# A change to a kernel

A Trainium2 kernel in raw Bass. Each change is traced through the code before it is run; then its result is given, and at the end why.

## The inputs

The reference program's inputs, by name, type and shape:

~~~text
x: float32 [32, 64, 256]
ctx_1024: float32 [32, 64, 128]
fside_BxSx2_0: float32 [32, 64, 2]
L0_xattn_Wq: float32 [256, 256]
L0_xattn_Wkv: float32 [128, 512]
L0_xattn_Wout: float32 [256, 256]
L0_xattn_bout: float32 [256]
L0_ffn_W1: float32 [1024, 256]
L0_ffn_b1: float32 [1024]
L0_ffn_W2: float32 [256, 1024]
L0_ffn_b2: float32 [256]
L0_ffn_s_act1: float32 [1]
L0_ffn_s_act2: float32 [1]
~~~

## The kernel

This version passes the check below. Parts that the changes do not touch are left out, as marked.

~~~python
import numpy as np
BATCH, SEQ, DIM, CTX = 32, 64, 256, 128
HEADS = 32
HD = DIM // HEADS
FFN = 1024
TOK = BATCH * SEQ
P = 128
TILES = TOK // P
GROUPS = 4
HG = HEADS // GROUPS
WIDE = 512
WT = WIDE // P
NWIDE = TOK // WIDE
CHUNK = 256
NCHUNK = TOK // CHUNK
KD = DIM // P
FT = FFN // P
HP = HEADS // 2
VC = HD + 1
AVN = 2 * 2 * VC
def _build(nc, t):
    import concourse.bass as bass
    from concourse import mybir
    f32, f16, bf16 = mybir.dt.float32, mybir.dt.float16, mybir.dt.bfloat16
    ALU = mybir.AluOpType
    ACT = mybir.ActivationFunctionType
    AX = mybir.AxisListType
    ReduceOp = bass.bass_isa.ReduceOp
    EPS = 1e-5
    ROUND = 1.5 * 2.0 ** 23
    SMIN, SMAX = -8.0, 7.0
    UMAX = 15.0
    QOFF = 128.0
    I32 = 2.0 ** 31
    FREQ = (1.0, float(np.float32(10000.0) ** np.float32(-0.5)))
    TWO_PI_HI = 6.28125
    TWO_PI_LO = float(2 * np.pi - 6.28125)
    PI_IN = 3.1415925
    SM_SCALE = float(1.0 / np.sqrt(HD).astype(np.float32))
    def sb(name, shape, dt=f32):
        return nc.alloc_sbuf_tensor(name, shape, dt)
    def sem(name):
        return nc.alloc_semaphore(name)
# ... lines 44 to 48 left out
    xln_or_v = sb("xln_or_v", [P, 2 * HP * AVN])
# ... lines 50 to 68 left out
    bout = sb("bout", [1, DIM])
    boutp = sb("boutp", [1, 3, DIM], bf16)
    bout_rows = sb("bout_rows", [3, DIM], bf16)
# ... lines 72 to 92 left out
    qk = sb("qk", [P, 2, 2 * GROUPS, HG, CHUNK], f16)
# ... lines 94 to 105 left out
    p32 = ctx_or_p32[:, :].rearrange("p (g n) -> p g n", g=GROUPS)
    p_hi, p_lo = (proj_or_probs[:, i * TOK:(i + 1) * TOK].bitcast(f16).rearrange("p (b n) -> p b n", b=2)
                  for i in range(2))
    vmov = xln_or_v[:, :].bitcast(f16).rearrange("p (b u n) -> p b u n", b=2, u=2)
    rden = sb("rden", [P, 2 * HP])
    on = trigT_or_o[:, 0:DIM].rearrange("p (s h d) -> p s h d", h=HP, s=2)
# ... lines 112 to 119 left out
    outt = prod_or_out[:, :].rearrange("p (b n d) -> p b n d", b=2, n=WT)
# ... lines 121 to 132 left out
    qk_scr = nc.dram_tensor("qk_scr", [2 * GROUPS, HG, 16, TOK], f16).ap()
    ksw_scr = nc.dram_tensor("ksw_scr", [GROUPS, P, TOK], f16).ap()
    ps = nc.alloc_psum_tensor("ps", [P, 8, 512], f32)
    ld_ctx0, ld_wk, ld_wq = sem("ld_ctx0"), sem("ld_wk"), sem("ld_wq")
    ld_pos, ld_ctx, ld_x0, ld_x, ld_wv, ld_misc, ld_wf = (
        sem("ld_" + n) for n in ("pos", "ctx", "x0", "x", "wv", "misc", "wf"))
    ld_id = sem("ld_id")
    dch, dch2 = sem("dve_chain"), sem("pool_chain")
    bn_ok, ag_ok = sem("bn_ok"), sem("ag_ok")
    rs_ok, xqa_ok, xqb_ok = sem("rs_ok"), sem("xqa_ok"), sem("xqb_ok")
    trig_arg, trig_ok, trigT_ps, trigT_sb, tab_ps, tab_sb = (
        sem(n) for n in ("trig_arg", "trig_ok", "trigT_ps", "trigT_sb", "tab_ps", "tab_sb"))
    v_ps, vhi_ok, vlo_ok = sem("v_ps"), sem("vhi_ok"), sem("vlo_ok")
    consts_ok = sem("consts_ok")
    var_ok, rstd_ok, nmr_ok, xln_ok, xT_ps, xT_sb = (
        sem(n) for n in ("var_ok", "rstd_ok", "nmr_ok", "xln_ok", "xT_ps", "xT_sb"))
# ... lines 149 to 152 left out
    scr_ok = [sem(f"scr{n}_ok") for n in range(NWIDE)]
    zeros_ok = sem("zeros_ok")
    ld_max = [sem("ld_max0"), sem("ld_max1")]
    ld_main = [sem("ld_main0"), sem("ld_main1")]
    s_ps, s_red = sem("s_ps"), sem("s_red")
    m_ps, m_sb, m_row = sem("m_ps"), sem("m_sb"), sem("m_row")
    st_ps, exp_ok, plo_ok = sem("st_ps"), sem("exp_ok"), sem("plo_ok")
    vm_ok = sem("vm_ok")
    av_ps, on_ok, rd_ok = sem("av_ps"), sem("on_ok"), sem("rd_ok")
    ot_ps, ot_sb = sem("ot_ps"), sem("ot_sb")
    wo_ps, x1_ok = sem("wo_ps"), sem("x1_ok")
    bout_ok, ld_bout, ld_rows = sem("bout_ok"), sem("ld_bout"), sem("ld_rows")
    wm_ok, wma_ok, isw_ok, wr_ok, wu_ok, wq_ok, bu_ok = (
        sem(n) for n in ("wm_ok", "wma_ok", "isw_ok", "wr_ok", "wu_ok", "wq_ok", "bu_ok"))
# ... lines 167 to 169 left out
        sem(n) for n in ("var2_ok", "rstd2_ok", "xq_ok", "xqT_ps", "xqT_sb"))
    h_ps, h_sb, h_ok, y_ps, y_ok = (sem(n) for n in ("h_ps", "h_sb", "h_ok", "y_ps", "y_ok"))
    out_ok = [sem("out0_ok"), sem("out1_ok")]
    x_tiles = t["x"].rearrange("(n p) d -> p n d", p=P)
    out_tiles = t["out"].rearrange("(n p) d -> p n d", p=P)
    ds = bass.ds
    LD_MISC = 16 * 5
    STORES = 16 * 4
    MAX_LOADS, MAIN_LOADS = 16 * (HG + 1), 16 * (HG + 2)
    TAIL = TILES // 4
    TABLE_BANKS = (6, 7, 2, 3)
    PARTS2 = ((0, TILES - WT), (TILES - WT, TILES))
    def lagged(it, j, lag):
        if j >= lag:
            return None if isinstance(it, int) and it == TAIL else (it, j - lag)
        return None if isinstance(it, int) and it == 0 else (it - 1, j - lag + 4)
    with nc.Block() as block:
        @block.sync
        def _(sp):
# ... lines 189 to 191 left out
            sp.dma_start(wk[:, :], t["wk"]).then_inc(ld_wk, 16)
            sp.dma_start(x_sb[:, WT:TILES, :], x_tiles[:, WT:TILES, :]).then_inc(ld_x, 16)
            sp.dma_start(wq[:, :, :], t["wq"].rearrange("(k p) n -> p k n", p=P)).then_inc(ld_wq, 16)
            sp.dma_start(ctxT[:, WIDE:TOK], t["ctxT"][:, WIDE:TOK]).then_inc(ld_ctx, 16)
            sp.dma_start(w2f.rearrange("p (k n) -> p k n", k=FT),
                         t["w2"].rearrange("(k p) n -> p k n", p=P)).then_inc(ld_w2, 16)
            sp.dma_start(bout[:, :], t["bout"].rearrange("(a n) -> a n", a=1)).then_inc(ld_bout, 16)
            sp.dma_start(wo[:, :, :], t["wo"].rearrange("e p n -> p e n")).then_inc(ld_misc, 16)
            sp.dma_start(b1[:, :], t["b1"]).then_inc(ld_misc, 16)
# ... lines 201 to 204 left out
            def store_scratch(n):
                tok = slice(n * WIDE, (n + 1) * WIDE)
                for w in (1, 0):
                    sp.wait_ge(hi_ok[w], n + 1)
                    sp.wait_ge(lo_ok[w], n + 1)
                    sp.dma_start(qk_scr[w * GROUPS:(w + 1) * GROUPS].rearrange("g h (i x) t -> (g h i) x t", x=4)[:, :, tok],
                                 hl[n][w].rearrange("p e a t -> p (e a) t")).then_inc(scr_ok[n], 16)
                    if w:
                        for a in range(2):
                            sp.dma_start(ksw_scr.rearrange("g (r e a) t -> (g r) e a t", e=2, a=2)[:, :, 1 - a, tok],
                                         hl[n][1][:, :, a, :]).then_inc(scr_ok[n], 16)
            q_scr, k_scr = qk_scr[0:GROUPS], qk_scr[GROUPS:]
            def load_max_operands(tok0, b):
                tk = ds(tok0, CHUNK)
                for h in range(HG):
                    sp.dma_start(qk[16 * h:16 * h + 16, b, GROUPS:, h, :],
                                 k_scr[:, h].rearrange("g r t -> r g t")[:, :, tk]).then_inc(ld_max[b], 16)
                sp.dma_start(qst[:, b, :, :], q_scr.rearrange("g h r t -> (h r) g t")[:, :, tk]
                             ).then_inc(ld_max[b], 16)
            def load_main_operands(tok0, b):
                tk = ds(tok0, CHUNK)
                for h in range(HG):
                    sp.dma_start(qk[16 * h:16 * h + 16, b, 0:GROUPS, h, :],
                                 q_scr[:, h].rearrange("g r t -> r g t")[:, :, tk]).then_inc(ld_main[b], 16)
                sp.dma_start(kst[:, b, :, :], k_scr.rearrange("g h r t -> (h r) g t")[:, :, tk]
                             ).then_inc(ld_main[b], 16)
                sp.dma_start(ksw[:, b, :, :], ksw_scr.rearrange("g r t -> r g t")[:, :, tk]
                             ).then_inc(ld_main[b], 16)
            sp.wait_ge(bout_ok, 3)
            for i in range(3):
                sp.dma_start(bout_rows[i:i + 1, :], boutp[0:1, i, :]).then_inc(ld_rows, 16)
            store_scratch(0)
            store_scratch(1)
            sp.wait_ge(scr_ok[0], STORES)
            sp.wait_ge(zeros_ok, 4)
            load_max_operands(0, 0)
            sp.wait_ge(scr_ok[1], STORES)
            load_main_operands(0, 0)
            store_scratch(2)
            sp.wait_ge(prod_half, 4 * NWIDE)
            sp.dma_start(w1f.rearrange("p (k n) -> p k n", k=KD),
                         t["w1"].rearrange("(k p) n -> p k n", p=P)).then_inc(ld_wf, 16)
            store_scratch(3)
            def max_row(it, j):
                sp.wait_ge(m_sb, 4 * it + j + 1)
                sp.dma_start(mgrp[0:P:32, j % 2, :, :], mrow[:, j % 2, :]).then_inc(m_row, 16)
            def loads(it, last):
                max_row(it, 0)
                if isinstance(it, int) and it == 0:
                    load_max_operands(CHUNK, 1)
                load_main_operands(it * 4 * P + CHUNK, 1)
                max_row(it, 1)
                if not last:
                    load_max_operands(it * 4 * P + 2 * CHUNK, 0)
                max_row(it, 2)
                if not last:
                    load_main_operands(it * 4 * P + 2 * CHUNK, 0)
                max_row(it, 3)
                if not last:
                    load_max_operands(it * 4 * P + 3 * CHUNK, 1)
# ... lines 265 to 268 left out
                loads(it, False)
            loads(NCHUNK // 2 - 1, True)
            sp.wait_ge(r2_ok, 3)
            for i in range(3):
                sp.dma_start(r2rows[i:i + 1, :], r2p[0:1, i, :]).then_inc(r2_ld, 16)
            for n in range(NWIDE):
                sp.wait_ge(y_ok, 2 * (n + 1))
                sp.dma_start(out_tiles[:, n * WT:(n + 1) * WT, :], outt[:, n % 2, :, :]).then_inc(out_ok[n % 2], 16)
            for o in out_ok:
                sp.wait_ge(o, 16 * NWIDE // 2)
        @block.gpsimd
        def _(pool):
            pool.memset(mhalf[:, :], -0.5).then_inc(consts_ok, 1)
            pool.memset(neg128[:, :], -QOFF).then_inc(consts_ok, 1)
            pool.memset(ones3[:, :], 1.0).then_inc(consts_ok, 1)
            pool.memset(rnd[:, 0:1], ROUND).then_inc(consts_ok, 1)
            pool.memset(rnd[:, 1:2], -ROUND).then_inc(consts_ok, 1)
            pool.memset(ones[:, :], 1.0).then_inc(zeros_ok, 1)
            pool.memset(qk[:, 0, 0:GROUPS, :, :].bitcast(f32), 0.0).then_inc(zeros_ok, 1)
            def rstd1(part, first, last):
                pool.wait_ge(var_ok, part + 1)
                nc.gpsimd.tensor_tensor(rstd[:, first:last], ve[:, first:last], mhalf[:, first:last],
                                        ALU.pow).then_inc(rstd_ok, 1)
            def max_of_weights(i, count):
                pool.wait_ge(wm_ok, count)
                pool.wait_ge(rstd_ok, 2)
                nc.gpsimd.partition_all_reduce(wmaxa[:, i:i + 1], wmax[:, i:i + 1], P, ReduceOp.absmax
                                               ).then_inc(wma_ok, 1)
                pool.wait_ge(wma_ok, count)
            def rotate(n):
                for o, w in enumerate((1, 0)):
                    for h, op in enumerate((ALU.subtract, ALU.add)):
                        pool.wait_ge(prod_half, 4 * n + 2 * o + h + 1)
                        nc.gpsimd.tensor_tensor(rot[w][:, h * WIDE:(h + 1) * WIDE], prod[:, 2 * h, :],
                                                prod[:, 2 * h + 1, :], op).then_inc(rot_half, 1)
                pool.wait_ge(hi_ok[0], n + 1)
                nc.gpsimd.tensor_tensor(hl[n][0][:, :, 1, :], rot[0].rearrange("p (e t) -> p e t", e=2),
                                        hl[n][0][:, :, 0, :], ALU.subtract).then_inc(lo_ok[0], 1)
            pool.wait_ge(consts_ok, 5)
            rstd1(0, 0, WT)
            pool.memset(qk[:, 0, GROUPS:, :, :].bitcast(f32), 0.0).then_inc(zeros_ok, 1)
            pool.memset(qk[:, 1, :, :, :].bitcast(f32), 0.0).then_inc(zeros_ok, 1)
            rstd1(1, WT, TILES)
            max_of_weights(1, 1)
            for n in range(NWIDE - 1):
                rotate(n)
            pool.wait_ge(xT_ps, KD * NWIDE)
            pool.memset(xln_or_v[:, :], 0.0).then_inc(dch2, 1)
            rotate(3)
            pool.wait_ge(dch2, 1)
            pool.wait_ge(lo_ok[0], NWIDE)
            for b in range(2):
                v = vmov[64 * b:64 * b + 64, :, 0, :].rearrange("p u (h s e c) -> p u h s e c", s=2, e=2, c=VC)
                for u in range(2):
                    pool.memset(v[:, u, :, b, :, HD], 1.0).then_inc(dch2, 1)
            pool.wait_ge(dch2, 5)
            def low_part(it, ph):
                for g in range(GROUPS):
                    pool.wait_ge(exp_ok, GROUPS * (4 * it + ph) + g + 1)
                    cols = slice(512 * g, 512 * g + 512)
                    nc.gpsimd.tensor_tensor(p_lo[:, ph % 2, cols], p32[:, g, :], p_hi[:, ph % 2, cols],
                                            ALU.subtract).then_inc(plo_ok, 1)
            low_part(0, 0)
            low_part(0, 1)
            pool.wait_ge(plo_ok, 2 * GROUPS)
            max_of_weights(0, 2)
            low_part(0, 2)
# ... lines 336 to 338 left out
            def rstd2(part):
                first, last = PARTS2[part]
                pool.wait_ge(var2_ok, part + 1)
                nc.gpsimd.tensor_tensor(rstd[:, first:last], ve[:, first:last], mhalf[:, first:last],
                                        ALU.pow).then_inc(rstd2_ok, 1)
# ... lines 344 to 347 left out
        def _(act):
            act.dma_start(ident[:, :], t["ident"]).then_inc(ld_id, 16)
            act.dma_start(sel[:, :], t["sel"]).then_inc(ld_id, 16)
            act.dma_start(wv[:, :], t["wv"]).then_inc(ld_wv, 16)
            act.wait_ge(consts_ok, 5)
            act.wait_ge(trig_arg, 1)
            nc.scalar.activation(trig[:, :], y8[:, :], ACT.Sin).then_inc(trig_ok, 1)
            def v_high(r):
                act.wait_ge(v_ps, r + 1)
                nc.scalar.activation(v_hi[:, r * WT:(r + 1) * WT, :].rearrange("p n d -> p (n d)"),
                                     ps[:, 6:8, :].rearrange("p b n -> p (b n)"), ACT.Copy).then_inc(vhi_ok, 1)
            def xT_copy(n):
                for k in range(KD):
                    act.wait_ge(xT_ps, KD * n + k + 1)
                    nc.scalar.activation(xT[:, k, ds(n * WIDE, WIDE)], ps[:, k, :], ACT.Copy).then_inc(xT_sb, 1)
            def norm1(n):
                if isinstance(n, int) and n < 2:
                    act.wait_ge(nmr_ok, n + 1)
                if not (isinstance(n, int) and n == 0):
                    act.wait_ge(xT_ps, KD * n)
                for i in range(WT):
                    ins = nc.scalar.activation(
                        xln[:, i, :], x_sb[:, ds(n * WT + i, 1), :].rearrange("p o d -> p (o d)"), ACT.Identity,
                        scale=rstd[:, ds(n * WT + i, 1)], bias=nmr[:, ds(n * WT + i, 1)])
                ins.then_inc(xln_ok, 1)
            def high_part(n, w):
                act.wait_ge(rot_half, 4 * n + 4 - 2 * w)
                if n == NWIDE - 1:
                    act.wait_ge(scr_ok[0], STORES)
                nc.scalar.activation(hl[n][w][:, :, 0, :], rot[w].rearrange("p (e t) -> p e t", e=2),
                                     ACT.Copy).then_inc(hi_ok[w], 1)
            norm1(0)
            xT_copy(0)
            act.wait_ge(trigT_ps, 1)
            nc.scalar.activation(trigT[:, :], ps[0:24, 2:4, :].bitcast(bf16).rearrange("p b n -> p (b n)"),
                                 ACT.Copy).then_inc(trigT_sb, 1)
            for i in range(8):
                act.wait_ge(tab_ps, i + 1)
                nc.scalar.activation(cs[:, i // 4, (i % 4) * WIDE:(i % 4 + 1) * WIDE],
                                     ps[:, TABLE_BANKS[i % 4], :], ACT.Copy).then_inc(tab_sb, 1)
            norm1(1)
            v_high(0)
# ... lines 390 to 398 left out
            def weight_round():
                act.wait_ge(isw_ok, 1)
                nc.scalar.activation(w2f[:, :], w2f[:, :], ACT.Identity, scale=ISW[:, 1:2], bias=rnd[:, 0:1]
                                     ).then_inc(wr_ok, 1)
                act.wait_ge(wr_ok, 1)
                for w in range(2):
                    act.wait_ge(lo_ok[w], NWIDE)
                nc.scalar.activation(w2q.rearrange("p k n -> p (k n)"), w2f[:, :], ACT.Identity,
                                     bias=rnd[:, 1:2]).then_inc(wu_ok, 1)
            def exps(it, ph, gs):
                p = 4 * it + ph
                for g in gs:
                    act.wait_ge(st_ps, GROUPS * p + g + 1)
                    if not (isinstance(it, int) and p < 1):
                        act.wait_ge(plo_ok, GROUPS * (p - 1) + g + 1)
                    if isinstance(it, int) and p == 0 and g == 0:
                        act.wait_ge(scr_ok[2], STORES)
                    if not (isinstance(it, int) and p < 2):
                        act.wait_ge(av_ps, 2 * (p - 1))
                    src = ps[:, 2 + g % 2, :]
                    nc.scalar.activation(p32[:, g, :], src, ACT.Exp, scale=SM_SCALE)
                    nc.scalar.activation(p_hi[:, ph % 2, 512 * g:512 * g + 512], src, ACT.Exp,
                                         scale=SM_SCALE).then_inc(exp_ok, 1)
            def v_copy(it, j):
                if isinstance(it, int) and 4 * it + j < 1:
                    act.wait_ge(dch2, 5)
                    act.wait_ge(vlo_ok, NWIDE)
                if not (isinstance(it, int) and 4 * it + j < 2):
                    act.wait_ge(av_ps, 2 * (4 * it + j - 1))
                for b in range(2):
                    for part, v in ((0, v_hi), (1, v_lo)):
                        dst = vmov[64 * b:64 * b + 64, j % 2, part, :].rearrange(
                            "p (h s e c) -> p h s e c", s=2, e=2, c=VC)[:, :, b, :, 0:HD]
                        src = v[64 * b:64 * b + 64, ds(it * 4 + j, 1), :].rearrange(
                            "p o (h e c) -> p (o h) e c", e=2, c=HD)
                        last = nc.scalar.activation(dst, src, ACT.Copy)
                last.then_inc(vm_ok, 1)
            def max_copy(it, ph):
                p = 4 * it + ph
                act.wait_ge(m_ps, p + 1)
                if not (isinstance(it, int) and p < 2):
                    act.wait_ge(m_row, 16 * (p - 1))
                nc.scalar.activation(mrow[:, ph % 2, :], ps[0:HEADS, 6, 256:384], ACT.Copy).then_inc(m_sb, 1)
            def oT_copy(it, ph):
                p = 4 * it + ph
                act.wait_ge(ot_ps, p + 1)
                if not (isinstance(it, int) and p < 1):
                    act.wait_ge(wo_ps, p)
                nc.scalar.activation(oT.rearrange("p e s q -> p s e q"),
                                     ps[:, 6, 0:256].rearrange("p (s e q) -> p s e q", s=2, e=2),
                                     ACT.Copy).then_inc(ot_sb, 1)
            def step(it, j):
                l, m, tail = lagged(it, j, 1), lagged(it, j, 3), isinstance(it, int) and it == TAIL
                if l:
                    v_copy(*l)
                    exps(*l, (0, 1))
                if m:
                    oT_copy(*m)
                if l:
                    exps(*l, (2,))
                if not tail:
                    max_copy(it, j)
                if l:
                    exps(*l, (3,))
                if isinstance(it, int) and it == 0:
                    if j == 0:
                        weight_round()
            for j in range(4):
                step(0, j)
            with act.Fori(1, TAIL) as it:
                for j in range(4):
                    step(it, j)
            def xqT_copy(n):
                act.wait_ge(xqT_ps, n + 1)
                if n > 1:
                    act.wait_ge(h_ps, FT * (n - 1))
                nc.scalar.activation(xqT[n % 2][:, :, :].rearrange("p k t -> p (k t)"), ps[:, 0, :].bitcast(bf16),
                                     ACT.Copy).then_inc(xqT_sb, 1)
            def hidden(n):
                for f in range(FT):
                    act.wait_ge(h_ps, FT * n + f + 1)
                    if f == 0 and n > 1:
                        act.wait_ge(y_ps, 2 * (n - 1))
                    nc.scalar.activation(hq[n % 2][:, f, :], ps[:, 1 + f % 4, :], ACT.Identity, scale=UA[:, 0:1],
                                         bias=b1u[:, f:f + 1]).then_inc(h_sb, 1)
                    if f == 5 and n and n + 1 < NWIDE:
                        xqT_copy(n + 1)
# ... lines 486 to 495 left out
        def _(dve):
            V = nc.vector
            chain = [0]
            def link(ins):
                chain[0] += 1
                ins.then_inc(dch, 1)
                dve.wait_ge(dch, chain[0])
# ... lines 503 to 515 left out
            def row_stats(tile):
                V.bn_stats(bnst[:, ds(tile, 1), :].rearrange("p o s -> p (o s)"),
                           x_sb[:, ds(tile, 1), :].rearrange("p o d -> p (o d)")).then_inc(bn_ok, 1)
            def variance(part, first, last, rows, done):
                dve.wait_ge(bn_ok, rows)
                b, m, v = bnst[:, first:last, :], mv[:, first:last, :], ve[:, first:last]
                V.tensor_tensor(m[:, :, 1], b[:, :, 1], b[:, :, 4], ALU.subtract)
                V.tensor_tensor(m[:, :, 0], b[:, :, 1], b[:, :, 4], ALU.add)
                V.scalar_tensor_tensor(out=v, in0=b[:, :, 2], scalar=EPS * DIM, in1=b[:, :, 5],
                                       op0=ALU.add, op1=ALU.add).then_inc(ag_ok, 1)
                dve.wait_ge(ag_ok, 2 * part + 1)
                V.tensor_tensor(m[:, :, 1], m[:, :, 1], m[:, :, 1], ALU.mult)
                V.tensor_scalar(m[:, :, 0], m[:, :, 0], 0.5, None, ALU.mult)
                V.tensor_scalar(v, v, 1.0 / DIM, None, ALU.mult).then_inc(ag_ok, 1)
                dve.wait_ge(ag_ok, 2 * part + 2)
                V.scalar_tensor_tensor(out=v, in0=m[:, :, 1], scalar=0.25, in1=v,
                                       op0=ALU.mult, op1=ALU.add).then_inc(done, 1)
            def three_parts(row, parts, done):
                for i in range(3):
                    V.tensor_copy(parts[:, i, :], row).then_inc(done, 1)
                    dve.wait_ge(done, i + 1)
                    if i < 2:
                        link(V.tensor_tensor(row, row, parts[:, i, :], ALU.subtract))
            def mean_over_deviation(part, first, last):
                dve.wait_ge(rstd_ok, part + 1)
                V.scalar_tensor_tensor(out=nmr[:, first:last], in0=mv[:, first:last, 0], scalar=-1.0,
                                       in1=rstd[:, first:last], op0=ALU.mult, op1=ALU.mult).then_inc(nmr_ok, 1)
            def v_low(r):
                dve.wait_ge(vhi_ok, r + 1)
                V.tensor_tensor(v_lo[:, r * WT:(r + 1) * WT, :].rearrange("p n d -> p (n d)"),
                                ps[:, 6:8, :].rearrange("p b n -> p (b n)"),
                                v_hi[:, r * WT:(r + 1) * WT, :].rearrange("p n d -> p (n d)"),
                                ALU.subtract).then_inc(vlo_ok, 1)
            def k_low(n):
                dve.wait_ge(hi_ok[1], n + 1)
                V.tensor_tensor(hl[n][1][:, :, 1, :], rot[1].rearrange("p (e t) -> p e t", e=2),
                                hl[n][1][:, :, 0, :], ALU.subtract).then_inc(lo_ok[1], 1)
            def weight_max(i):
                dve.wait_ge((ld_wf, ld_w2)[i], 16)
                V.tensor_reduce(wmax[:, i:i + 1], (w1f, w2f[:, :])[i], AX.X, ALU.max,
                                apply_absolute_value=True).then_inc(wm_ok, 1)
            def weight_scale(i):
                dve.wait_ge(wma_ok, 2 - i)
                link(V.tensor_scalar(SW[:, i:i + 1], wmaxa[:, i:i + 1], 1.0 / SMAX, None, ALU.mult))
                V.reciprocal(ISW[:, i:i + 1], SW[:, i:i + 1]).then_inc(isw_ok, 1)
# ... lines 561 to 573 left out
            def weight_round():
                link(V.tensor_scalar(w1f, w1f, ISW[:, 0:1], ROUND, ALU.mult, ALU.add))
                V.tensor_scalar(w1q.rearrange("p k n -> p (k n)"), w1f, ROUND, SMIN, ALU.subtract, ALU.max
                                ).then_inc(wu_ok, 1)
            def weight_clip(i):
                dve.wait_ge(wu_ok, 2 - i)
                q = (w1q, w2q)[i].rearrange("p k n -> p (k n)")
                V.tensor_scalar(q, q, SMIN, SMAX, ALU.max, ALU.min).then_inc(wq_ok, 1)
            def products(n, w):
                o = 1 - w
                if True:
                    dve.wait_ge(proj_ps[w], n + 1)
                    for h in range(2):
                        if not (isinstance(n, int) and n == 0 and o == 0):
                            dve.wait_ge(rot_half, 4 * n + 2 * o + h - 1)
                        for eo, trg in ((0, h), (1, 1 - h)):
                            ins = V.tensor_tensor(prod[:, 2 * h + eo, :], ps[:, 2 + 2 * w + eo, :],
                                                  cs[:, trg, ds(n * WIDE, WIDE)], ALU.mult)
                        ins.then_inc(prod_half, 1)
# ... lines 593 to 606 left out
            V.tensor_copy(ident16[:, :], ident[:, :]).then_inc(consts_ok, 1)
            dve.wait_ge(ld_x, 16)
            with dve.Fori(1, NWIDE) as n:
                for i in range(WT):
                    row_stats(n * WT + i)
            variance(1, WT, TILES, TILES, var_ok)
            mean_over_deviation(1, WT, TILES)
            weight_max(1)
            dve.wait_ge(ld_bout, 16)
            three_parts(bout[:, :], boutp, bout_ok)
            dve.wait_ge(tab_sb, 8)
            for n in range(NWIDE):
                products(n, 1)
                v_low(n)
                products(n, 0)
                k_low(n)
                if n == 0:
                    weight_scale(1)
            def reduces(it, ph, gs):
                p = 4 * it + ph
                for g in gs:
                    dve.wait_ge(s_ps, GROUPS * p + g + 1)
                    V.tensor_reduce(nmax[:, ph % 2, HG * g:HG * g + HG],
                                    ps[:, g % 2, :].rearrange("p (h k) -> p h k", k=SEQ), AX.X, ALU.max,
                                    negate=True).then_inc(s_red, 1)
# ... lines 632 to 651 left out
            def residual(it, ph):
                p = 4 * it + ph
                dve.wait_ge(wo_ps, p + 1)
                xt = x_sb[:, ds(p, 1), :].rearrange("p o d -> p (o d)")
                V.tensor_tensor(xt, ps[:, 7, 0:DIM], xt, ALU.add).then_inc(x1_ok, 1)
            def step(it, j):
                tail = isinstance(it, int) and it == TAIL
                if (m := lagged(it, j, 3)):
                    normalise(*m)
                if tail and j == 1:
                    norm2_factors(0)
                    norm2(0)
                if not tail:
                    reduces(it, j, (0, 1))
                if (l := lagged(it, j, 4)):
                    residual(*l)
                if not tail:
                    reduces(it, j, (2, 3))
                if isinstance(it, int) and it == 0:
                    if j == 1:
                        weight_max(0)
                    if j == 2:
                        weight_clip(1)
                    if j == 3:
                        weight_scale(0)
                        biases()
                if (m := lagged(it, j, 4)):
                    dve.wait_ge(x1_ok, 4 * m[0] + m[1] + 1)
                    row_stats(4 * m[0] + m[1])
                if isinstance(it, int) and it == TAIL:
                    after_tail_step(j)
            def norm2_factors(part):
                first, last = PARTS2[part]
                dve.wait_ge(rstd2_ok, part + 1)
                V.tensor_scalar(rs[:, first:last], rstd[:, first:last], IS12[:, 0:1], None, ALU.mult).then_inc(rs_ok, 1)
            def norm2(n):
                dve.wait_ge(rs_ok, 1 if n < NWIDE - 1 else 2)
                for i in range(WT):
                    tl = n * WT + i
                    ins = V.tensor_scalar(xq[:, i, :], x_sb[:, tl, :], mv[:, tl, 0:1], rs[:, tl:tl + 1],
                                          ALU.subtract, ALU.mult)
                ins.then_inc(xqa_ok, 1)
                if n:
                    dve.wait_ge(xqT_ps, n)
                dve.wait_ge(xqa_ok, n + 1)
                V.tensor_scalar(xq16[:, :, :], xq[:, :, :], ROUND, ROUND, ALU.add, ALU.subtract).then_inc(xqb_ok, 1)
                dve.wait_ge(xqb_ok, n + 1)
                V.tensor_scalar(xq16[:, :, :], xq16[:, :, :], SMIN, SMAX, ALU.max, ALU.min).then_inc(xq_ok, 1)
            def clip_hidden(n, fs):
                for f in fs:
                    dve.wait_ge(h_sb, FT * n + f + 2)
                    h = hq[n % 2][:, f:f + 2, :]
                    V.tensor_scalar(h, h, QOFF, QOFF + UMAX, ALU.max, ALU.min).then_inc(h_ok, 1)
            def finish(n, b):
                dve.wait_ge(y_ps, 2 * n + b + 1)
                if b == 0 and n > 1:
                    dve.wait_ge(out_ok[n % 2], 16 * (n // 2))
                V.scalar_tensor_tensor(
                    out=outt[:, n % 2, 2 * b:2 * b + 2, :].rearrange("p n d -> p (n d)"),
                    in0=ps[:, 5 + b, :], scalar=C12[:, 1:2],
                    in1=x_sb[:, n * WT + 2 * b:n * WT + 2 * b + 2, :].rearrange("p n d -> p (n d)"),
                    op0=ALU.mult, op1=ALU.add).then_inc(y_ok, 1)
            def constant_row():
                dve.wait_ge(r2_ps, 1)
                V.tensor_tensor(r2[:, :], ps[0:1, 1, 0:DIM], b2i[:, :], ALU.add).then_inc(r2_read, 1)
# ... lines 717 to 748 left out
        def _(pe):
            T = nc.tensor
            def v_round(r):
                if r:
                    pe.wait_ge(vhi_ok, r)
                    pe.wait_ge(vlo_ok, r)
                for i in range(WT):
                    tl = r * WT + i
                    ins = T.matmul(ps[:, 6 + i // 2, (i % 2) * DIM:(i % 2 + 1) * DIM],
                                   ctxT[:, tl * P:(tl + 1) * P], wv[:, :], start=True, stop=True)
                ins.then_inc(v_ps, 1)
            def x_transposes(n):
                pe.wait_ge(xln_ok, n + 1)
                if not (isinstance(n, int) and n == 0):
                    pe.wait_ge(xT_sb, KD * n)
                for k in range(KD):
                    for i in range(WT):
                        ins = T.transpose(ps[:, k, i * P:(i + 1) * P], xln[:, i, k * P:(k + 1) * P], ident[:, :])
                    ins.then_inc(xT_ps, 1)
            def project_k(n):
                if n:
                    pe.wait_ge(prod_half, 4 * n - 2)
                for eo in range(2):
                    ins = T.matmul(ps[:, 4 + eo, :], wk[:, eo * P:(eo + 1) * P],
                                   ctxT[:, n * WIDE:(n + 1) * WIDE], start=True, stop=True)
                ins.then_inc(proj_ps[1], 1)
            def project_q(n):
                if n:
                    pe.wait_ge(prod_half, 4 * n)
                pe.wait_ge(xT_sb, KD * (n + 1))
                for eo in range(2):
                    for k in range(KD):
                        ins = T.matmul(ps[:, 2 + eo, :], wq[:, k, eo * P:(eo + 1) * P],
                                       xT[:, k, n * WIDE:(n + 1) * WIDE], start=(k == 0), stop=(k == KD - 1))
                ins.then_inc(proj_ps[0], 1)
# ... lines 784 to 788 left out
            pe.wait_ge(trig_ok, 2)
            pe.wait_ge(consts_ok, 7)
            for i in range(TILES):
                ins = T.transpose(ps[0:24, 2 + i // 8, :].bitcast(bf16)[:, (i % 8) * P:(i % 8 + 1) * P],
                                  trig3[:, i, :], ident16[:, :])
            ins.then_inc(trigT_ps, 1)
            pe.wait_ge(trigT_sb, 1)
            for i in range(8):
                if i >= 4:
                    pe.wait_ge(tab_sb, i - 3)
                T.matmul(ps[:, TABLE_BANKS[i % 4], :], sel16[:, (i // 4) * P:(i // 4 + 1) * P],
                         trigT[:, (i % 4) * WIDE:(i % 4 + 1) * WIDE], start=True, stop=True).then_inc(tab_ps, 1)
            pe.wait_ge(ld_wv, 16)
            pe.wait_ge(tab_sb, 6)
            v_round(0)
            pe.wait_ge(ld_wq, 16)
            pe.wait_ge(tab_sb, 8)
            project_q(0)
            pe.wait_ge(ld_ctx, 16)
            for n in range(1, NWIDE):
                project_k(n)
                x_transposes(n)
                v_round(n)
                project_q(n)
            def max_logits(it, ph, gs):
                p, b = 4 * it + ph, ph // 2
                if gs[0] == 0:
                    pe.wait_ge(ld_max[b], MAX_LOADS * (it + 1))
                for g in gs:
                    if not (isinstance(it, int) and GROUPS * p + g < 2):
                        pe.wait_ge(s_red, GROUPS * p + g - 1)
                    for s in range(2):
                        c = (ph % 2) * P + s * SEQ
                        ins = T.matmul(ps[64 * s:64 * s + 64, g % 2, :], qst[:, b, g, c:c + SEQ],
                                       qk[:, b, GROUPS + g, :, c:c + SEQ], start=True, stop=True)
                    ins.then_inc(s_ps, 1)
            def logits(it, ph, gs):
                p, b = 4 * it + ph, ph // 2
                if gs[0] == 0:
                    pe.wait_ge(ld_main[b], MAIN_LOADS * (it + 1))
                for g in gs:
                    if not (isinstance(it, int) and GROUPS * p + g < 2):
                        pe.wait_ge(exp_ok, GROUPS * p + g - 1)
                    for st, mo in ((kst, qk), (ksw, qk)):
                        for s in range(2):
                            c = (ph % 2) * P + s * SEQ
                            T.matmul(ps[64 * s:64 * s + 64, 2 + g % 2, :], st[:, b, g, c:c + SEQ],
                                     mo[:, b, g, :, c:c + SEQ], start=(st is kst), stop=False)
                if gs[0] == 0:
                    pe.wait_ge(m_row, 16 * (p + 1))
                for g in gs:
                    R = slice(32 * g, 32 * g + 1)
                    for s in range(2):
                        ins = T.matmul(ps[64 * s:64 * s + 64, 2 + g % 2, :], ones[R, :],
                                       mgrp[R, ph % 2, :, s * SEQ:s * SEQ + SEQ], start=False, stop=True)
                    ins.then_inc(st_ps, 1)
            def max_transpose(it, ph):
                p = 4 * it + ph
                pe.wait_ge(s_red, GROUPS * (p + 1))
                if not (isinstance(it, int) and p < 3):
                    pe.wait_ge(ot_sb, p - 2)
                T.transpose(ps[0:HEADS, 6, 256:384], nmax[:, ph % 2, :], ident[:, :]).then_inc(m_ps, 1)
            def attend(it, ph, half):
                p = 4 * it + ph
                if half == 0:
                    pe.wait_ge(vm_ok, p + 1)
                    if not (isinstance(it, int) and p < 1):
                        pe.wait_ge(on_ok, p)
                pe.wait_ge(plo_ok, GROUPS * p + 2 * half + 2)
                for hp in range(HP // 2 * half, HP // 2 * (half + 1)):
                    out = ps[:, 4 + hp // 8, (hp % 8) * AVN:(hp % 8 + 1) * AVN]
                    for i, (pr, part) in enumerate(((p_hi, 0), (p_hi, 1), (p_lo, 0))):
                        ins = T.matmul(out, pr[:, ph % 2, hp * P:(hp + 1) * P],
                                       vmov[:, ph % 2, part, hp * AVN:(hp + 1) * AVN],
                                       start=(i == 0), stop=(i == 2))
                    if hp % 8 == 7:
                        ins.then_inc(av_ps, 1)
            def o_transposes(it, ph, copied):
                p = 4 * it + ph
                pe.wait_ge(on_ok, p + 1)
                pe.wait_ge(m_sb, copied)
                if not (isinstance(it, int) and p < 1):
                    pe.wait_ge(ot_sb, p)
                for s in range(2):
                    ins = T.transpose(ps[:, 6, s * P:(s + 1) * P], on[:, s, :, :].rearrange("p h d -> p (h d)"), ident[:, :])
                ins.then_inc(ot_ps, 1)
            def out_project(it, ph):
                p = 4 * it + ph
                pe.wait_ge(ot_sb, p + 1)
                if isinstance(it, int) and p == 0:
                    pe.wait_ge(ld_misc, LD_MISC)
                    pe.wait_ge(ld_rows, 48)
                if not (isinstance(it, int) and p < 1):
                    pe.wait_ge(x1_ok, p)
                for e in range(2):
                    T.matmul(ps[:, 7, 0:DIM], oT[:, e, :, :].rearrange("p s q -> p (s q)"), wo[:, e, :],
                             start=(e == 0), stop=False)
                ins = T.matmul(ps[:, 7, 0:DIM], ones3[:, :], bout_rows[:, :], start=False, stop=True)
                ins.then_inc(wo_ps, 1)
            def step(it, j):
                tail = isinstance(it, int) and it == TAIL
                l, a, o, w = (lagged(it, j, lag) for lag in (1, 2, 3, 4))
                if not tail:
                    max_logits(it, j, (0, 1))
                if w:
                    out_project(*w)
                if a:
                    attend(*a, 0)
                if not tail:
                    max_logits(it, j, (2, 3))
                if l:
                    logits(*l, (0, 1))
                if o:
                    o_transposes(*o, TILES if tail else 4 * it + j)
                if a:
                    attend(*a, 1)
                if l:
                    logits(*l, (2,))
                    logits(*l, (3,))
                if not tail:
                    max_transpose(it, j)
            for j in range(4):
                step(0, j)
            with pe.Fori(1, TAIL) as it:
                for j in range(4):
                    step(it, j)
            def constant_row():
                pe.wait_ge(wq_ok, 1)
                for f in range(FT):
                    ins = T.matmul(ps[0:1, 1, 0:DIM], neg128[:, :], w2q[:, f, :], start=(f == 0), stop=(f == FT - 1))
                ins.then_inc(r2_ps, 1)
            def xq_transposes(n):
                pe.wait_ge(xq_ok, n + 1)
                if n:
                    pe.wait_ge(xqT_sb, n)
                for k in range(KD):
                    for i in range(WT):
                        c = k * WIDE + i * P
                        ins = T.transpose(ps[:, 0, :].bitcast(bf16)[:, c:c + P], xq16[:, i, k * P:(k + 1) * P],
                                          ident16[:, :])
                ins.then_inc(xqT_ps, 1)
            def ffn1(n, f):
                if f == 0:
                    pe.wait_ge(xqT_sb, n + 1)
                if n or f > 3:
                    pe.wait_ge(h_sb, FT * n + f - 3)
                for k in range(KD):
                    ins = T.matmul(ps[:, 1 + f % 4, :], w1q[:, k, f * P:(f + 1) * P], xqT[n % 2][:, k, :],
                                   start=(k == 0), stop=(k == KD - 1))
                ins.then_inc(h_ps, 1)
            def ffn2(n, i):
                if i == 0:
                    pe.wait_ge(h_ok, FT // 2 * (n + 1))
                if i % 2 == 0 and n:
                    pe.wait_ge(y_ok, 2 * n - 1 + i // 2)
                out = ps[:, 5 + i // 2, (i % 2) * DIM:(i % 2 + 1) * DIM]
                for f in range(FT):
# ... lines 946 to 972 left out
def kernel(**inputs):
# ... lines 974 to 1003 left out
    for name, v in lay.items():
        v = np.ascontiguousarray(v)
        arrays[f"in_{name}"] = v
        t[name] = nc.dram_tensor(f"in_{name}", v.shape, _mybir.dt.from_np(v.dtype), kind="ExternalInput").ap()
    t["out"] = nc.dram_tensor("out_y", (TOK, DIM), _mybir.dt.float32, kind="ExternalOutput").ap()
# ... lines 1009 to 1012 left out
~~~

## The check

Each version is built for the chip and then run in the instruction-level simulator with its race detector on. The run must end, and the outputs must be finite and agree with the reference within bounds. A version can fail by a data race, a semaphore race, a deadlock, NaN or inf, wrong values, a read of memory that it has not written, or a refusal by the build. The simulator fills memory that was never written with NaN and refuses most reads of bytes that still belong to an earlier tile.

## Change 1, to the kernel above

~~~diff
--- before.py
+++ after.py
@@ -156,7 +156,7 @@
     ld_main = [sem("ld_main0"), sem("ld_main1")]
     s_ps, s_red = sem("s_ps"), sem("s_red")
     m_ps, m_sb, m_row = sem("m_ps"), sem("m_sb"), sem("m_row")
-    st_ps, exp_ok, plo_ok = sem("st_ps"), sem("exp_ok"), sem("plo_ok")
+    st_ps, exp_ok, phi_ok, plo_ok = sem("st_ps"), sem("exp_ok"), sem("phi_ok"), sem("plo_ok")
     vm_ok = sem("vm_ok")
     av_ps, on_ok, rd_ok = sem("av_ps"), sem("on_ok"), sem("rd_ok")
     ot_ps, ot_sb = sem("ot_ps"), sem("ot_sb")
@@ -177,7 +177,8 @@
     STORES = 16 * 4
     MAX_LOADS, MAIN_LOADS = 16 * (HG + 1), 16 * (HG + 2)
     TAIL = TILES // 4
-    TABLE_BANKS = (6, 7, 2, 3)
+    ZERO_PARTS = 4
+    TABLE_BANKS = (0, 1, 2, 3)
     PARTS2 = ((0, TILES - WT), (TILES - WT, TILES))
     def lagged(it, j, lag):
         if j >= lag:
@@ -230,13 +231,10 @@
                              ).then_inc(ld_main[b], 16)
                 sp.dma_start(ksw[:, b, :, :], ksw_scr.rearrange("g r t -> r g t")[:, :, tk]
                              ).then_inc(ld_main[b], 16)
-            sp.wait_ge(bout_ok, 3)
-            for i in range(3):
-                sp.dma_start(bout_rows[i:i + 1, :], boutp[0:1, i, :]).then_inc(ld_rows, 16)
             store_scratch(0)
             store_scratch(1)
             sp.wait_ge(scr_ok[0], STORES)
-            sp.wait_ge(zeros_ok, 4)
+            sp.wait_ge(zeros_ok, 3)
             load_max_operands(0, 0)
             sp.wait_ge(scr_ok[1], STORES)
             load_main_operands(0, 0)
@@ -245,12 +243,16 @@
             sp.dma_start(w1f.rearrange("p (k n) -> p k n", k=KD),
                          t["w1"].rearrange("(k p) n -> p k n", p=P)).then_inc(ld_wf, 16)
             store_scratch(3)
+            sp.wait_ge(bout_ok, 3)
+            for i in range(3):
+                sp.dma_start(bout_rows[i:i + 1, :], boutp[0:1, i, :]).then_inc(ld_rows, 16)
             def max_row(it, j):
                 sp.wait_ge(m_sb, 4 * it + j + 1)
                 sp.dma_start(mgrp[0:P:32, j % 2, :, :], mrow[:, j % 2, :]).then_inc(m_row, 16)
             def loads(it, last):
                 max_row(it, 0)
                 if isinstance(it, int) and it == 0:
+                    sp.wait_ge(zeros_ok, 3 + ZERO_PARTS)
                     load_max_operands(CHUNK, 1)
                 load_main_operands(it * 4 * P + CHUNK, 1)
                 max_row(it, 1)
@@ -272,10 +274,13 @@
             for i in range(3):
                 sp.dma_start(r2rows[i:i + 1, :], r2p[0:1, i, :]).then_inc(r2_ld, 16)
             for n in range(NWIDE):
-                sp.wait_ge(y_ok, 2 * (n + 1))
-                sp.dma_start(out_tiles[:, n * WT:(n + 1) * WT, :], outt[:, n % 2, :, :]).then_inc(out_ok[n % 2], 16)
+                for b in range(2):
+                    sp.wait_ge(y_ok, 2 * n + b + 1)
+                    tl = n * WT + 2 * b
+                    sp.dma_start(out_tiles[:, tl:tl + 2, :], outt[:, n % 2, 2 * b:2 * b + 2, :]
+                                 ).then_inc(out_ok[n % 2], 16)
             for o in out_ok:
-                sp.wait_ge(o, 16 * NWIDE // 2)
+                sp.wait_ge(o, 16 * NWIDE)
         @block.gpsimd
         def _(pool):
             pool.memset(mhalf[:, :], -0.5).then_inc(consts_ok, 1)
@@ -295,26 +300,31 @@
                 nc.gpsimd.partition_all_reduce(wmaxa[:, i:i + 1], wmax[:, i:i + 1], P, ReduceOp.absmax
                                                ).then_inc(wma_ok, 1)
                 pool.wait_ge(wma_ok, count)
+            def clear_part(i):
+                size = 2 * GROUPS // ZERO_PARTS
+                pool.memset(qk[:, 1, i * size:(i + 1) * size, :, :].bitcast(f32), 0.0).then_inc(zeros_ok, 1)
             def rotate(n):
                 for o, w in enumerate((1, 0)):
                     for h, op in enumerate((ALU.subtract, ALU.add)):
                         pool.wait_ge(prod_half, 4 * n + 2 * o + h + 1)
                         nc.gpsimd.tensor_tensor(rot[w][:, h * WIDE:(h + 1) * WIDE], prod[:, 2 * h, :],
                                                 prod[:, 2 * h + 1, :], op).then_inc(rot_half, 1)
+                if n < 2:
+                    clear_part(ZERO_PARTS - 2 + n)
+                if n == NWIDE - 1:
+                    pool.wait_ge(xT_ps, KD * NWIDE)
+                    pool.memset(xln_or_v[:, :], 0.0).then_inc(dch2, 1)
                 pool.wait_ge(hi_ok[0], n + 1)
                 nc.gpsimd.tensor_tensor(hl[n][0][:, :, 1, :], rot[0].rearrange("p (e t) -> p e t", e=2),
                                         hl[n][0][:, :, 0, :], ALU.subtract).then_inc(lo_ok[0], 1)
             pool.wait_ge(consts_ok, 5)
             rstd1(0, 0, WT)
             pool.memset(qk[:, 0, GROUPS:, :, :].bitcast(f32), 0.0).then_inc(zeros_ok, 1)
-            pool.memset(qk[:, 1, :, :, :].bitcast(f32), 0.0).then_inc(zeros_ok, 1)
+            for i in range(ZERO_PARTS - 2):
+                clear_part(i)
             rstd1(1, WT, TILES)
-            max_of_weights(1, 1)
-            for n in range(NWIDE - 1):
+            for n in range(NWIDE):
                 rotate(n)
-            pool.wait_ge(xT_ps, KD * NWIDE)
-            pool.memset(xln_or_v[:, :], 0.0).then_inc(dch2, 1)
-            rotate(3)
             pool.wait_ge(dch2, 1)
             pool.wait_ge(lo_ok[0], NWIDE)
             for b in range(2):
@@ -322,9 +332,10 @@
                 for u in range(2):
                     pool.memset(v[:, u, :, b, :, HD], 1.0).then_inc(dch2, 1)
             pool.wait_ge(dch2, 5)
+            max_of_weights(1, 1)
             def low_part(it, ph):
                 for g in range(GROUPS):
-                    pool.wait_ge(exp_ok, GROUPS * (4 * it + ph) + g + 1)
+                    pool.wait_ge(phi_ok, GROUPS * (4 * it + ph) + g + 1)
                     cols = slice(512 * g, 512 * g + 512)
                     nc.gpsimd.tensor_tensor(p_lo[:, ph % 2, cols], p32[:, g, :], p_hi[:, ph % 2, cols],
                                             ALU.subtract).then_inc(plo_ok, 1)
@@ -411,14 +422,18 @@
                     act.wait_ge(st_ps, GROUPS * p + g + 1)
                     if not (isinstance(it, int) and p < 1):
                         act.wait_ge(plo_ok, GROUPS * (p - 1) + g + 1)
+                    nc.scalar.activation(p32[:, g, :], ps[:, 2 + g % 2, :], ACT.Exp, scale=SM_SCALE
+                                         ).then_inc(exp_ok, 1)
+            def high_probs(it, ph, gs):
+                p = 4 * it + ph
+                for g in gs:
+                    act.wait_ge(exp_ok, GROUPS * p + g + 1)
                     if isinstance(it, int) and p == 0 and g == 0:
                         act.wait_ge(scr_ok[2], STORES)
-                    if not (isinstance(it, int) and p < 2):
+                    if not (isinstance(it, int) and p < 2) and g == 0:
                         act.wait_ge(av_ps, 2 * (p - 1))
-                    src = ps[:, 2 + g % 2, :]
-                    nc.scalar.activation(p32[:, g, :], src, ACT.Exp, scale=SM_SCALE)
-                    nc.scalar.activation(p_hi[:, ph % 2, 512 * g:512 * g + 512], src, ACT.Exp,
-                                         scale=SM_SCALE).then_inc(exp_ok, 1)
+                    nc.scalar.activation(p_hi[:, ph % 2, 512 * g:512 * g + 512], p32[:, g, :], ACT.Copy
+                                         ).then_inc(phi_ok, 1)
             def v_copy(it, j):
                 if isinstance(it, int) and 4 * it + j < 1:
                     act.wait_ge(dch2, 5)
@@ -451,15 +466,24 @@
                 l, m, tail = lagged(it, j, 1), lagged(it, j, 3), isinstance(it, int) and it == TAIL
                 if l:
                     v_copy(*l)
-                    exps(*l, (0, 1))
+                if l:
+                    exps(*l, (0, 1,))
+                if l:
+                    high_probs(*l, (0,))
                 if m:
                     oT_copy(*m)
+                if l:
+                    high_probs(*l, (1,))
                 if l:
                     exps(*l, (2,))
                 if not tail:
                     max_copy(it, j)
                 if l:
+                    high_probs(*l, (2,))
+                if l:
                     exps(*l, (3,))
+                if l:
+                    high_probs(*l, (3,))
                 if isinstance(it, int) and it == 0:
                     if j == 0:
                         weight_round()
@@ -610,18 +634,19 @@
                 for i in range(WT):
                     row_stats(n * WT + i)
             variance(1, WT, TILES, TILES, var_ok)
-            mean_over_deviation(1, WT, TILES)
-            weight_max(1)
-            dve.wait_ge(ld_bout, 16)
-            three_parts(bout[:, :], boutp, bout_ok)
             dve.wait_ge(tab_sb, 8)
             for n in range(NWIDE):
                 products(n, 1)
+                if n == 0:
+                    mean_over_deviation(1, WT, TILES)
                 v_low(n)
+                if n == 2:
+                    dve.wait_ge(ld_bout, 16)
+                    three_parts(bout[:, :], boutp, bout_ok)
+                if n == 3:
+                    weight_max(1)
                 products(n, 0)
                 k_low(n)
-                if n == 0:
-                    weight_scale(1)
             def reduces(it, ph, gs):
                 p = 4 * it + ph
                 for g in gs:
@@ -668,6 +693,8 @@
                 if not tail:
                     reduces(it, j, (2, 3))
                 if isinstance(it, int) and it == 0:
+                    if j == 0:
+                        weight_scale(1)
                     if j == 1:
                         weight_max(0)
                     if j == 2:
@@ -705,7 +732,7 @@
             def finish(n, b):
                 dve.wait_ge(y_ps, 2 * n + b + 1)
                 if b == 0 and n > 1:
-                    dve.wait_ge(out_ok[n % 2], 16 * (n // 2))
+                    dve.wait_ge(out_ok[n % 2], 32 * (n // 2))
                 V.scalar_tensor_tensor(
                     out=outt[:, n % 2, 2 * b:2 * b + 2, :].rearrange("p n d -> p (n d)"),
                     in0=ps[:, 5 + b, :], scalar=C12[:, 1:2],
@@ -792,15 +819,14 @@
                 ins = T.transpose(ps[0:24, 2 + i // 8, :].bitcast(bf16)[:, (i % 8) * P:(i % 8 + 1) * P],
                                   trig3[:, i, :], ident16[:, :])
             ins.then_inc(trigT_ps, 1)
+            pe.wait_ge(ld_wv, 16)
+            v_round(0)
             pe.wait_ge(trigT_sb, 1)
             for i in range(8):
                 if i >= 4:
                     pe.wait_ge(tab_sb, i - 3)
                 T.matmul(ps[:, TABLE_BANKS[i % 4], :], sel16[:, (i // 4) * P:(i // 4 + 1) * P],
                          trigT[:, (i % 4) * WIDE:(i % 4 + 1) * WIDE], start=True, stop=True).then_inc(tab_ps, 1)
-            pe.wait_ge(ld_wv, 16)
-            pe.wait_ge(tab_sb, 6)
-            v_round(0)
             pe.wait_ge(ld_wq, 16)
             pe.wait_ge(tab_sb, 8)
             project_q(0)
@@ -889,21 +915,22 @@
                 tail = isinstance(it, int) and it == TAIL
                 l, a, o, w = (lagged(it, j, lag) for lag in (1, 2, 3, 4))
                 if not tail:
-                    max_logits(it, j, (0, 1))
+                    max_logits(it, j, (0, 1,))
                 if w:
                     out_project(*w)
                 if a:
                     attend(*a, 0)
                 if not tail:
-                    max_logits(it, j, (2, 3))
+                    max_logits(it, j, (2, 3,))
                 if l:
-                    logits(*l, (0, 1))
+                    logits(*l, (0, 1,))
                 if o:
                     o_transposes(*o, TILES if tail else 4 * it + j)
                 if a:
                     attend(*a, 1)
                 if l:
                     logits(*l, (2,))
+                if l:
                     logits(*l, (3,))
                 if not tail:
                     max_transpose(it, j)
~~~

### Trace

1. Hunks in order.
 - New semaphore `phi_ok`; `ZERO_PARTS = 4`; `TABLE_BANKS` from (6,7,2,3) to (0,1,2,3).
 - SP: the `bout_rows` DMAs move behind `store_scratch(3)`; `zeros_ok` waits become 3 and, before `load_max_operands(CHUNK, 1)`, 7; the output goes out in halves with `out_ok` totals doubled.
 - Pool: `qk[:, 1]` cleared in four parts, the `xln_or_v` memset moves inside `rotate(3)`, `max_of_weights(1, 1)` moves after the `dch2` wait, and `low_part` waits on `phi_ok`.
 - ACT: `exps` writes only `p32`; `high_probs` makes `p_hi` from `p32`; `step` is reordered.
 - DVE: `mean_over_deviation(1)`, `three_parts`, `weight_max(1)` and `weight_scale(1)` move; `finish` waits for 32 * (n // 2).
 - PE: `v_round(0)` moves before the table matmuls and `wait_ge(tab_sb, 6)` goes; its `step` keeps its order.

2. Table banks. Do the matmuls for i=0,1 overwrite transposes of x in banks 0 and 1 that ACT still reads? ACT runs `xT_copy(0)`, then the `trigT` copy with `trigT_sb`. PE waits `trigT_sb >= 1` before table 0. The Trainium skill's PSUM page gives ScalarE a strict FIFO, and that completed copy is behind both xT copies. For i=4..7 the waits are `tab_sb` 1..4, one per reused bank. `x_transposes(1)` writes banks 0 and 1 after PE's `tab_sb >= 8`. The `trigT` bits in banks 2 and 3 were read before `trigT_sb`. No overlap remains.

3. `v_round(0)`. It writes banks 6 and 7, which the tables no longer use, so the lost `tab_sb >= 6` guarded nothing else. It waits `ld_wv`, an ACT DMA issued at the start of that queue. Its `ctxT` columns 0..511 come under left-out lines 784 to 788, which still precede it on PE. `v_round(1)` waits `vhi_ok` and `vlo_ok` at 1. Closed on the printed order.

4. Does moving `mean_over_deviation(1)` form a cycle? DVE waits `tab_sb` 8, which ACT delivers before `norm1(1)`. `products(0,1)` needs `proj_ps[1]` 1, with no `rot_half` wait at n=0, o=0. Then `rstd_ok` 2 comes from Pool's `rstd1(1)`, before `rotate(0)`, and needs `var_ok` 2, already issued. `nmr_ok` 2 lets ACT run `norm1(1)` and then `v_high(0)`, and `v_low(0)` follows. The chain runs forward.

5. Clearing. `size` = 2, so parts cover `qk[:, 1]` indices 0-1, 2-3, 4-5, 6-7. `zeros_ok`: ones 1, `qk[:,0,0:4]` 2, `qk[:,0,4:]` 3, parts 0 and 1 give 4 and 5, `rotate(0)` 6, `rotate(1)` 7. SP waits 3 before buffer 0 loads, and 7 before the first buffer 1 load. Both `load_max_operands(CHUNK, 1)` and the `load_main_operands(CHUNK, 1)` after it sit behind the 7. Pool reaches 7 without anything SP issues after that wait. PE reads buffer 1 only after `ld_max[1]` or `ld_main[1]`.

6. `rotate(3)`. The first halves need `prod_half` 13..16, and 16 follows `project_q(3)`, which PE issues after `x_transposes(3)`. So `xT_ps >= 8` adds no cycle, and the memset follows the last reads of `xln`. `rot[1]` of trip n+1 needs products(n+1,1), which DVE issues after `k_low(n)`, itself behind `hi_ok[1]`. `rot[0]` is reused behind `hi_ok[0]` for ACT's read and, for Pool's own low part, behind the `prod_half` of `products(n+1,0)`, which waits `rot_half` 4n+5, raised by a Pool instruction issued after that low part. The all-ones memsets wait `dch2 >= 1`, and `v_copy` waits 5.

7. Weight scale path. `weight_max(1)` at n=3 gives `wm_ok` 1; Pool then does `max_of_weights(1,1)` giving `wma_ok` 1; DVE in step (0,0) waits 1 and raises `isw_ok`; ACT's `weight_round` waits 1 after `max_copy(0,0)`. That copy needs `m_ps` 1, from `s_red` 4, and DVE has issued the four reduces before `weight_scale(1)`. Pool's `max_of_weights(0,2)` needs `wm_ok` 2 from step (0,1), and DVE needs `wu_ok` 1 only in step (0,2). `link` counts in issue order outside loops, so `dch` stays matched. No cycle.

8. `bout`. `three_parts` at n=2 raises `bout_ok` to 3; SP waits after `store_scratch(3)`, and DVE at n=2 waits for nothing that SP issues so late. `out_project` at p=0 waits `ld_rows` 48, three DMAs. Closed.

9. `exps` and PSUM. `exp_ok` now means only that bank 2 + g%2 was read into `p32`. `logits` g waits 4p+g-1: for p=5, g=0 that is 19, the exp of (4,2), the last user of bank 2. `high_probs` reads no PSUM, so the early signal is sufficient.

10. Is `p32` protected both ways? Rewriting group g waits `plo_ok` 4(p-1)+g+1. That low part waited `phi_ok` of the same group, so both readers are finished. The read in `high_probs` waits `exp_ok` 4p+g+1, raised already by an earlier ACT instruction: an explicit wait for the read-after-write. `low_part` then waits `phi_ok` 4p+g+1, which follows both writes.

11. `exps` loses `scr_ok[2]`. Could `p32` lie over scratch data still being stored? `p32` is over `ctx_or_p32`, whereas `p_hi` and `p_lo` are over `proj_or_probs`, and `high_probs` keeps the wait at p=0, g=0. The `hl` allocation is left out. `ctxT` is read until `project_k(3)` and `v_round(3)`, so live hl data there is implausible; those reads precede `st_ps` 1 on PE.

12. `p_hi` reuse. The `av_ps` wait 2(p-1) is kept at g=0 only. For p=2 it is 2, both halves of `attend(0)`; g=1..3 follow on ACT's strict FIFO. The Pool reader of p-2 is behind the `plo_ok` waits. For a loop `it` the isinstance test fails, so the wait is emitted at g=0.

13. ACT step cycle test at (0,3): `exps` (0,1) of p=2 need `logits(2)` and `plo_ok` 5, 6; phi of p=1 was completed in the preceding step. `oT_copy(0)` needs `o_transposes(0)`, which PE issues after `logits` (0,1) and which needs `m_sb` 3, copied earlier. `high_probs` 1 sits behind it, but PE's `attend(1, ·)` needs only p=1. `logits` g=2 needs `exp_ok` 9, already there. Tail steps reverse nothing.

14. Output. Each parity has n and n+2, two DMAs each: 64 in total = 16 * NWIDE. `finish(2,0)` waits 32, exactly the full counts of both halves of n=0; no later DMA on that semaphore can be out, since it needs `y_ok` 5. `y_ok` 2n+b+1 matches one increment per finish. Slices 2b..2b+2 match. Intermediate counts are never used.

15. Values and legality. Copying fp32 `p32` to f16 SBUF on ScalarE is an ordinary operand; hi + lo still represents `p32`. Pool touches no PSUM. One semaphore is added.

16. No fault is found. The riskiest new access is the early rewrite of PSUM bank 2 + g%2 under the changed `exp_ok`, closed because `high_probs` reads `p32[:, g, :]`. Residual risk lies in left-out aliases. The forecast is a pass.

Verdict before the run: it passes the check (chance of passing: 88 in 100).

### Result

The version passed the check.

## Why change 1 passed

A near version failed with a data race:

~~~text
RaceCondition: Single-core race (core 0)
WRITE(qk) without proper synchronization with prior op READ(qk) which is PE instruction #216, but this WRITE is only synchronized with PE instructions through #213. The current op is SDMA packets on HWDGE queue of SP (qSPDynamicHW) engines 0,1,2,3,4,5,6,7,8,9,10,11,12,13,14,15 (#84 on engine 0).
Prior Instruction I-2147 :  PE Matmult out=[dt.float32@ps_set+1536:[[4096, 64], [1, 512]]] in=[dt.float16@qk_set+6272:[[32768, 128], [256, 8], [1, 64]], dt.float16@ksw_set+896:[[2048, 128], [1, 64]]] start_tensor_calc=False stop_tensor_calc=False tile_size=(128, 64) tile_position=(0, 0) 
[cut]
~~~

From that version to this one (the hunks that bear on the fault; 16 others are left out):

~~~diff
--- before.py
+++ after.py
@@ -893,23 +916,23 @@
                 l, a, o, w = (lagged(it, j, lag) for lag in (1, 2, 3, 4))
                 if not tail:
-                    max_logits(it, j, (0, 1))
+                    max_logits(it, j, (0, 1,))
+                if w:
+                    out_project(*w)
                 if a:
                     attend(*a, 0)
                 if not tail:
-                    max_logits(it, j, (2, 3))
+                    max_logits(it, j, (2, 3,))
                 if l:
-                    logits(*l, (0, 1))
+                    logits(*l, (0, 1,))
                 if o:
                     o_transposes(*o, TILES if tail else 4 * it + j)
                 if a:
                     attend(*a, 1)
-                if w:
-                    out_project(*w)
                 if l:
                     logits(*l, (2,))
+                if l:
+                    logits(*l, (3,))
                 if not tail:
                     max_transpose(it, j)
-                if l:
-                    logits(*l, (3,))
             for j in range(4):
                 step(0, j)
~~~

The fragile place is the reuse of `qk` by the main loads. `max_row(it, 2)` waits `m_sb` at 4*it+3, and then `load_main_operands(it * 4 * P + 2 * CHUNK, 0)` overwrites buffer 0, groups 0 to 3. No semaphore tells SP directly that `logits` has finished. The cover is indirect: `max_transpose` raises `m_ps`, `max_copy` waits for it and raises `m_sb`. It reaches only PE work issued before `max_transpose`. Here `logits(*l, (3,))` stands before `max_transpose(it, j)`, as in the kernel before the change.

The near version issues `logits(*l, (3,))` after it. Its message fits: `qk_set+6272` is 3*2048+128, so buffer 0, g=3, column 128; `ksw_set+896` is 3*256+128; `ps_set+1536` is bank 3. That is `logits` of ph=1, g=3, s=0 on `ksw`, issued in step j=2. PE #213 is likely `max_transpose`, and #216 the third matmul after it. The SP write is likely the buffer 0 main load, the printed load of groups 0 to 3.

The rule comes from the code, and the message confirms it. The Trainium skill supports it: MATMULs complete in program order, so a signal covers earlier ones, never later ones. On a chip (not run) the DMA could overwrite operands still being read.

The trace in hindsight. The deciding fact stands only in step 1, "its `step` keeps its order"; no step followed `m_ps` and `m_sb` to the SP loads that overwrite `qk`. Step 5 treated only the clearing before the first loads of each buffer, and step 13 sought cycles, not operand reuse.



Steps 3 and 11 rested on left-out lines. Step 11's "implausible" was a guess, and step 13's "Tail steps reverse nothing" was asserted without a trace, with the body of `after_tail_step` left out. The pass settles for the simulator the alias doubt, the tail order and the `p32` handoff. Step 16 named bank 2 + g%2 as the riskiest access; the near run points to `qk`.

To carry over. When PE instructions are moved around one whose semaphore chain also releases a DMA buffer, list every matmul that reads that buffer and check that each is still issued before the signalling instruction, following the chain through the other engines to the DMA.
